# A change to a kernel

A Trainium2 kernel in raw Bass. Each change is traced through the code before it is run; then its result is given, and at the end why.

## The inputs

From the reference program:

~~~python
kernel_name = 'mk_flamingo_gated_d2_seqx_r8_b98d10'
~~~

The reference program's inputs, by name, type and shape:

~~~text
x: float32 [32, 128, 128]
ctx_1024: float32 [32, 128, 128]
g_xattn: float32 [2]
g_ffn: float32 [2]
L0_xattn_Wq: float32 [128, 128]
L0_xattn_bq: float32 [128]
L0_xattn_Wk: float32 [128, 128]
L0_xattn_bk: float32 [128]
L0_xattn_Wv: float32 [128, 128]
L0_xattn_bv: float32 [128]
L0_xattn_Wo: float32 [128, 128]
L0_xattn_bo: float32 [128]
L0_ffn_ln_scale: float32 [128]
L0_ffn_ln_bias: float32 [128]
L0_ffn_attn_w: float32 [128, 128]
L0_ffn_attn_b: float32 [128]
L0_ffn_gate_w: float32 [8, 128]
L0_ffn_w1: float32 [8, 128, 512]
L0_ffn_b1: float32 [8, 512]
L0_ffn_w2: float32 [8, 512, 128]
L0_ffn_b2: float32 [8, 128]
L0_ffn_next_w: float32 [128, 128]
L0_ffn_next_b: float32 [128]
L1_xattn_Wq: float32 [128, 1024]
L1_xattn_Wk: float32 [128, 1024]
L1_xattn_Wv: float32 [128, 1024]
L1_xattn_Wo: float32 [1024, 128]
L1_xattn_bo: float32 [128]
L1_ffn_router_w: float32 [8, 128]
L1_ffn_gate_w: float32 [8, 352, 128]
L1_ffn_up_w: float32 [8, 352, 128]
L1_ffn_down_w: float32 [8, 128, 352]
~~~

## The kernel

This version passes the check below. Parts that the changes do not touch are left out, as marked.

~~~python
from contextlib import ExitStack
import numpy as np
import concourse.bass as bass
from concourse import mybir
ALU = mybir.AluOpType
ACT = mybir.ActivationFunctionType
F32 = mybir.dt.float32
F16 = mybir.dt.float16
BF16 = mybir.dt.bfloat16
I32 = mybir.dt.int32
AX = mybir.AxisListType
P = 128
B = 32
PAIRS = B // 2
H = 16
# ... lines 16 to 32 left out
SPLIT_STEP = SPLIT // (SPLIT_TO - SPLIT_FROM)
ROW = P + 4
def both_products(nc, out, pairs, start=True, stop=True):
    last = None
    for n, (lhsT, rhs) in enumerate(pairs):
        last = nc.tensor.matmul(out, lhsT, rhs, start=start and n == 0, stop=stop and n == len(pairs) - 1,
                                skip_group_check=True)
# ... lines 40 to 42 left out
def prepare(nc, ctx, normed, raw, A, k):
    def sb(name, shape, dt=F32):
        return ctx.enter_context(nc.sbuf_tensor(name, shape, dt))
# ... lines 46 to 51 left out
    k.tg = sb("tg", [P, 4])
# ... lines 53 to 68 left out
    k.M_hi, k.M_lo = k.M[:, 0], k.M[:, 1]
# ... lines 70 to 81 left out
    k.rows_cleared = ctx.enter_context(nc.semaphore("rows_cleared"))
    k.x_landed = ctx.enter_context(nc.semaphore("x_landed"))
    k.ffn0_landed = ctx.enter_context(nc.semaphore("ffn0_landed"))
    k.norms = Norms(nc, normed, k)
    k.pick_strip = k.norms.shared[:, 1, 1].rearrange("p u n -> p (u n)").bitcast(BF16).rearrange("p (j n) -> p j n", j=4)
    k.w_raw = raw.enter_context(nc.sbuf_tensor("w_raw", [P, SPLIT], F32))
    k.wvT = raw.enter_context(nc.sbuf_tensor("wvT", [P, H // 2, P], F32))
    k.wo1 = raw.enter_context(nc.sbuf_tensor("wo1", [P, H // 2, P], F32))
    k.norms.xn = k.w_raw[:, 0:8 * P].rearrange("p (w s u n) -> p w s u n", w=2, s=2, u=2)
    k.late_landed = ctx.enter_context(nc.semaphore("late_landed"))
    k.folded = ctx.enter_context(nc.semaphore("folded"))
    k.M_hi_ready = ctx.enter_context(nc.semaphore("M_hi_ready"))
    k.M_lo_ready = ctx.enter_context(nc.semaphore("M_lo_ready"))
    k.split_landed = ctx.enter_context(nc.semaphore("split_landed"))
    k.first_rows = [ctx.enter_context(nc.semaphore("first_rows_" + name)) for name in ("0", "1", "2")]
    k.second_rows = ctx.enter_context(nc.semaphore("second_rows"))
    k.rows_landed = [ctx.enter_context(nc.semaphore("rows_landed_" + name)) for name in ("even", "odd")]
    k.down_landed = ctx.enter_context(nc.semaphore("down_landed"))
    with ExitStack() as tmp:
        def tb(name, shape, dt=F32):
            return tmp.enter_context(nc.sbuf_tensor(name, shape, dt))
        def sem(name):
            return tmp.enter_context(nc.semaphore(name))
# ... lines 105 to 109 left out
        banks = [tmp.enter_context(nc.psum_tensor(f"setup_bank{n}", [P, 512], F32)) for n in range(7)]
        names = "small_landed g_landed tg_ready zeroed const_ready moved_ready split_hi numbered centred".split()
        small_landed, g_landed, tg_ready, zeroed, const_ready, moved_ready, split_hi, numbered, centred = map(sem, names)
        with nc.Block() as block:
# ... lines 114 to 131 left out
            def _(pool):
# ... lines 133 to 143 left out
                for half in range(2):
                    nc.gpsimd.affine_select(out=k.pick_half[:, :, :], in_=k.pick_half[:, :, :], compare_op=ALU.not_equal,
                                            fill=1.0, base=-HD1 * half, pattern=[[-1, H // 2], [0, P]], channel_multiplier=1)\
                        .then_inc(const_ready, 1)
                    pool.wait_ge(const_ready, 7 + half)
# ... lines 149 to 155 left out
            def _(act):
                act.wait_ge(g_landed, 32)
                nc.scalar.activation(k.tg[:, :], k.gates[:, :], ACT.Tanh).then_inc(tg_ready, 1)
            @block.tensor
            def _(pe):
                pe.wait_ge(const_ready, 2)
                pe.wait_ge(small_landed, 16 * 7)
                for n in range(6):
                    nc.tensor.transpose(banks[n][:, 0:P], small[:, n, :], k.ident[:, :]).then_inc(moved_ready, 1)
                pe.wait_ge(centred, 3)
                nc.tensor.transpose(banks[6][:, 0:E], router_c[:, :], k.ident[0:E, 0:E]).then_inc(moved_ready, 1)
            @block.vector
            def _(dve):
# ... lines 169 to 185 left out
                for n in range(3):
                    dve.wait_ge(moved_ready, n + 1)
                    nc.vector.tensor_copy(k.w0T_hi[:, n, :], banks[n][:, 0:P]).then_inc(split_hi, 1)
                for n in range(3):
                    dve.wait_ge(split_hi, n + 1)
                    nc.vector.tensor_tensor(k.w0T_lo[:, n, :], banks[n][:, 0:P], k.w0T_hi[:, n, :], ALU.subtract).then_inc(split_hi, 1)
                dve.wait_ge(moved_ready, 7)
                dve.wait_ge(tg_ready, 1)
                nc.vector.tensor_scalar(k.wo0[:, :], banks[3][:, 0:P], k.tg[:, 0:1], None, ALU.mult).then_inc(split_hi, 1)
                nc.vector.tensor_copy(k.attn_wT[:, :], banks[4][:, 0:P]).then_inc(split_hi, 1)
                nc.vector.tensor_copy(k.next_wT[:, :], banks[5][:, 0:P]).then_inc(split_hi, 1)
                nc.vector.tensor_copy(k.routerT[:, :], banks[6][:, 0:E]).then_inc(split_hi, 1)
                dve.wait_ge(split_hi, 10)
                dve.wait_ge(zeroed, 9)
def keep_awake(nc, k, bank, count):
    for n in range(count):
        nc.tensor.matmul(bank[:, :], k.pick_half[:, 0, :], k.pick_half[:, 0:4, :].rearrange("p h n -> p (h n)"), start=True, stop=True)
# ... lines 203 to 206 left out
LOADS = 4
FIRST_LOADS = 16 * (2 + 5)
TOKEN_LOADS = 16 * 2 * (LOADS - 1)
def load_tokens(sp, A, k, n, landed):
    some = slice(n * (B // LOADS), (n + 1) * (B // LOADS))
    sp.dma_start(k.x_sb[:, some, 0:P], A["x"][some].rearrange("b t d -> t b d")).then_inc(landed, 16)
    sp.dma_start(k.ctx_sb[:, some, :], A["ctx_1024"][:, some]).then_inc(landed, 16)
def load_weights(nc, sp, A, k):
# ... lines 215 to 219 left out
    for t, name in ((k.wvT, "L1_xattn_Wv"), (k.wo1, "L1_xattn_Wo")):
# ... lines 221 to 238 left out
def load_rows(nc, sp, k, i, landed, before=None):
# ... lines 240 to 247 left out
class Norms:
    def __init__(self, nc, ctx, k):
        def sb(name, shape):
            return ctx.enter_context(nc.sbuf_tensor("n_" + name, shape, F32))
        def sem(name):
            return ctx.enter_context(nc.semaphore("n_" + name))
        self.nc, self.k = nc, k
        self.carrier = sb("carrier", [P, 3])
        self.half = sb("half", [P, 2, 2])
# ... lines 257 to 261 left out
        self.primed, self.bn_done, self.stats_ready, self.var_ready, self.rstd_ready, self.ready = map(
            sem, "primed bn_done stats_ready var_ready rstd_ready ready".split())
    def x(self, n):
        return self.k.x_sb[:, bass.ds(n, 1), 0:P].rearrange("p a n -> p (a n)")
    def prime(self):
        nc = self.nc
        nc.vector.memset(self.half[:, :, :], -0.5).then_inc(self.primed, 1)
        nc.vector.memset(self.carrier[:, 0:2], 0.0).then_inc(self.primed, 1)
    def statistics(self, dve, g, w, wait=True):
        nc = self.nc
        for u in range(2):
            nc.vector.bn_stats(self.bn[:, u, :], self.x(2 * g + u)).then_inc(self.bn_done, 1)
        alone(nc, dve, self.carrier, self.bn_done, 2 * g + 2)
        for u in range(2):
            nc.vector.bn_aggr(self.stats[:, w, u, :], self.bn[:, u, :]).then_inc(self.stats_ready, 1)
        dve.wait_ge(self.stats_ready, 2 * g + 2)
        if wait:
            dve.wait_ge(self.rstd_ready, g - 1)
        nc.vector.tensor_scalar(self.var[:, w, 0, :], self.stats[:, w, :, 1], EPS, None, ALU.add).then_inc(self.var_ready, 1)
        nc.vector.tensor_scalar(self.var[:, w, 1, :], self.stats[:, w, :, 1], 1.0 + EPS, EPS * EPS, ALU.mult, ALU.add).then_inc(self.var_ready, 1)
    def deviations(self, pool, g, w, wait=True):
        pool.wait_ge(self.var_ready, 2 * g + 2)
        if wait:
            pool.wait_ge(self.ready, 4 * (g - 1))
        self.nc.gpsimd.tensor_tensor(self.rstd[:, w, :, :], self.var[:, w, :, :], self.half[:, :, :], ALU.pow).then_inc(self.rstd_ready, 1)
# ... lines 287 to 299 left out
def first_attention(nc, A, k):
# ... lines 301 to 304 left out
    with ExitStack() as ctx:
        def sb(name, shape, dt=F32):
            return ctx.enter_context(nc.sbuf_tensor("l0_" + name, shape, dt))
        def sem(name):
            return ctx.enter_context(nc.semaphore("l0_" + name))
# ... lines 310 to 314 left out
        xn = k.norms.shared[:, 0]
        bias_row = sb("bias_row", [P, P])
        T_hi = sb("T_hi", [P, P], F16)
        T_lo = sb("T_lo", [P, P], F16)
        qk_hi = sb("qk_hi", [P, 2, 2, P], F16)
        qk_lo = sb("qk_lo", [P, 2, 2, P], F16)
        stack = sb("stack", [P, DEEP, 2, 4, P], F16)
        V = sb("V", [P, 2, H, G])
        neg_max = k.norms.shared[:, 1, 0]
        neg_maxT = sb("neg_maxT", [P, P], BF16)
        probs = (k.downT[:, 0:2].rearrange("p c e n -> p (c e n)").rearrange("p (r n) -> p r n", r=R),
                 k.M[:, :, :, :].rearrange("p a h n -> p (a h n)").bitcast(F32).rearrange("p (r n) -> p r n", r=R))
        sums = k.downT[:, 2].rearrange("p e n -> p (e n)")[:, 0:4 * P]
        inv = sb("inv", [P, H])
        heads_out, headsT = (k.norms.shared[:, 0, w, 1, :] for w in range(2))
        a_bank, b_bank = ([ctx.enter_context(nc.psum_tensor(f"l0_{name}{n}", [P, 512], F32)) for n in range(2)] for name in ("a", "b"))
        front_bank, stack_bank, misc_bank, sum_bank = (
            ctx.enter_context(nc.psum_tensor(f"l0_{name}", [P, 512], F32)) for name in ("front", "stack_bank", "misc", "sum_bank"))
        names = ("primed bn_done stats_ready norm_step xn_ready cT_hi_ready cT_ready bias_added T_moved T_hi_ready T_lo_ready qk_done qk_hi_ready "
                 "qk_lo_ready v_done V_ready q_stacked k_stacked stack_q stack_k scored max_ready maxT_moved maxT_ready shifted "
                 "exp_done pv_done sums_ready sums_moved inv_ready heads_ready heads_moved headsT_ready projected x_done tokens_landed w_hi_ready").split()
        (primed, bn_done, stats_ready, norm_step, xn_ready, cT_hi_ready, cT_ready, bias_added, T_moved, T_hi_ready, T_lo_ready, qk_done, qk_hi_ready,
         qk_lo_ready, v_done, V_ready, q_stacked, k_stacked, stack_q, stack_k, scored, max_ready, maxT_moved, maxT_ready, shifted,
         exp_done, pv_done, sums_ready, sums_moved, inv_ready, heads_ready, heads_moved, headsT_ready, projected, x_done, tokens_landed, w_hi_ready) = map(sem, names)
        def row(t, n):
            return t[:, bass.ds(n, 1), 0:P].rearrange("p a n -> p (a n)")
        def every_step(engine, step):
            for n in range(FIRST, DEEP * LOOP[0]):
                step(n, n, lambda ahead, n=n: 0 <= n + ahead < B)
            with engine.Fori(*LOOP) as i:
                for s in range(DEEP):
                    step(DEEP * i + s, DEEP * LOOP[0] + s, lambda ahead: True)
            for n in range(DEEP * LOOP[1], LAST):
                step(n, n, lambda ahead, n=n: 0 <= n + ahead < B)
# ... lines 349 to 358 stand in the diff
                for n in range(1, LOADS):
                    load_tokens(sp, A, k, n, tokens_landed)
                k.ffn0_total = load_weights(nc, sp, A, k)
                for e in range(E):
                    sp.dma_start(k.expert_rows[e * REGION:(e + 1) * REGION, :].rearrange("(j p) w -> p j w", p=P),
                                 k.empty_row[:, :].rearrange("p (a w) -> p a w", a=1).broadcast_to([P, REGION // P, ROW])).then_inc(k.rows_cleared, 16)
            @block.vector
            def _(dve):
                nc.vector.memset(taker[:, :], 0.0).then_inc(primed, 1)
                nc.vector.memset(work[:, :, 2:3], -0.5).then_inc(primed, 1)
                nc.vector.memset(carrier[:, 0:2], 0.0).then_inc(primed, 1)
                nc.vector.memset(work[:, :, 3:4], EPS).then_inc(primed, 1)
# ... lines 371 to 373 left out
                nc.vector.tensor_scalar(bias_row[:, :], k.bo[:, 0, :], k.tg[:, 0:1], None, ALU.mult).then_inc(primed, 1)
                dve.wait_ge(primed, 7)
                def statistics(n, s):
                    if s == B // LOADS:
                        dve.wait_ge(tokens_landed, TOKEN_LOADS)
                    if s >= 2:
                        dve.wait_ge(xn_ready, n - 1)
                    nc.vector.bn_stats(bn[:, s % 2, :], row(k.x_sb, n)).then_inc(bn_done, 1)
                    alone(nc, dve, carrier, bn_done, n + 1)
                    nc.vector.bn_aggr(stats[:, s % 2, :], bn[:, s % 2, :]).then_inc(stats_ready, 1)
                def transposed_lo(n):
                    dve.wait_ge(T_hi_ready, n + 1)
                    nc.vector.tensor_tensor(T_lo[:, :], front_bank[:, 0:P], T_hi[:, :], ALU.subtract).then_inc(T_lo_ready, 1)
                def projected_lo(n, s):
                    dve.wait_ge(qk_hi_ready, 2 * n + 2)
                    for m in range(2):
                        nc.vector.scalar_tensor_tensor(out=qk_lo[:, s % 2, m, :], in0=front_bank[:, (2 + m) * P:(3 + m) * P],
                                                       scalar=k.bias0[:, m:m + 1], in1=qk_hi[:, s % 2, m, :],
                                                       op0=ALU.add, op1=ALU.subtract).then_inc(qk_lo_ready, 1)
                def values(n, s, beside):
# ... lines 394 to 396 left out
                    nc.vector.tensor_tensor(V[:, s % 2, :, 0:D0], front_bank[:, P:2 * P].rearrange("p (h d) -> p h d", h=H),
                                            k.bv0[:, :].rearrange("p (h d) -> p h d", h=H), ALU.add).then_inc(V_ready, 1)
                def maxima(n, s, r):
                    dve.wait_ge(scored, 2 * n + r // 2 + 1)
                    nc.vector.tensor_reduce(neg_max[:, s % 2, G * r:G * r + 4], a_bank[r % 2][:, :].rearrange("p (j n) -> p j n", j=4),
                                            AX.X, ALU.max, negate=True).then_inc(max_ready, 1)
                def maxima_out(n):
                    dve.wait_ge(maxT_moved, n + 1)
                    nc.vector.tensor_copy(neg_maxT[:, :], misc_bank[:, 0:P]).then_inc(maxT_ready, 1)
                def divide(n):
                    O = sum_bank[:, :].rearrange("p (h g) -> p h g", g=G)
# ... lines 408 to 413 left out
                def heads_transposed(n):
                    dve.wait_ge(heads_moved, n + 1)
                    nc.vector.tensor_copy(headsT[:, :], misc_bank[:, P:2 * P]).then_inc(headsT_ready, 1)
                def add_to_x(n):
                    dve.wait_ge(projected, n + 1)
                    dve.wait_ge(bias_added, n + 1)
                    nc.vector.tensor_tensor(row(k.x_sb, n), misc_bank[:, 2 * P:3 * P], row(k.x_sb, n), ALU.add).then_inc(x_done, 1)
                def step(n, s, live):
# ... lines 422 to 431 left out
                    if live(-2):
                        divide(n - 2)
                    if live(1):
                        maxima(n + 1, s + 1, 2)
                    if live(0):
                        values(n, s, live(3))
                    if live(3):
                        projected_lo(n + 3, s + 3)
                    if live(1):
                        maxima(n + 1, s + 1, 3)
                    if live(-2):
                        heads_transposed(n - 2)
# ... lines 444 to 462 stand in the diff
                def step(n, s, live):
                    if not live(5):
                        return
                    b, w = n + 5, (s + 5) % 2
                    pool.wait_ge(stats_ready, b + 1)
                    if s + 5 >= 2:
                        pool.wait_ge(T_moved, b - 1)
                    normalise(nc, pool, stats[:, w, :], row(k.x_sb, b), xn[:, w, 0, :], work[:, w, :], norm_step, 3 * b).then_inc(xn_ready, 1)
                    nc.gpsimd.tensor_copy(row(k.cT_hi, b), row(k.ctx_sb, b)).then_inc(cT_hi_ready, 1)
                    pool.wait_ge(cT_hi_ready, b + 1)
                    nc.gpsimd.tensor_tensor(row(k.cT_lo, b), row(k.ctx_sb, b), row(k.cT_hi, b), ALU.subtract).then_inc(cT_ready, 1)
                    pool.wait_ge(xn_ready, b + 1)
                    nc.gpsimd.tensor_tensor(taker[:, 1:2], taker[:, 0:1], taker[:, 0:1], ALU.add)
                    nc.gpsimd.tensor_tensor(row(k.x_sb, b), row(k.x_sb, b), bias_row[:, :], ALU.add).then_inc(bias_added, 1)
                def split(c):
                    some = bass.ds(c * SPLIT_STEP, SPLIT_STEP)
                    nc.gpsimd.tensor_copy(k.w_hi[:, some], k.w_raw[:, some]).then_inc(w_hi_ready, 1)
                    pool.wait_ge(w_hi_ready, c + 1)
                    nc.gpsimd.tensor_tensor(k.w_lo[:, some], k.w_raw[:, some], k.w_hi[:, some], ALU.subtract)
                for n in range(FIRST, SPLIT_FROM):
                    step(n, n, lambda ahead, n=n: 0 <= n + ahead < B)
                pool.wait_ge(k.split_landed, 16 * 4)
                with pool.Fori(SPLIT_FROM // DEEP, SPLIT_TO // DEEP) as i:
                    for s in range(DEEP):
# ... lines 487 to 494 stand in the diff
                nc.scalar.activation(carrier[:, 2:3], carrier[:, 0:1], ACT.Exp).then_inc(exp_done, R)
                act.wait_ge(k.x_landed, FIRST_LOADS)
                def transposed_hi(n):
                    act.wait_ge(T_moved, n + 1)
                    nc.scalar.activation(T_hi[:, :], front_bank[:, 0:P], ACT.Copy).then_inc(T_hi_ready, 1)
                def projected_hi(n, s):
                    act.wait_ge(qk_done, n + 1)
                    for m in range(2):
                        nc.scalar.activation(qk_hi[:, s % 2, m, :], front_bank[:, (2 + m) * P:(3 + m) * P], ACT.Identity,
                                             bias=k.bias0[:, m:m + 1]).then_inc(qk_hi_ready, 1)
                def stacked(n, s, m, done, ready):
                    act.wait_ge(done, n + 1)
                    nc.scalar.activation(stack[:, s % DEEP, m].rearrange("p j n -> p (j n)"), stack_bank[:, :], ACT.Copy).then_inc(ready, 1)
                def exponentials(n, s, r):
                    act.wait_ge(shifted, 2 * n + r // 2 + 1)
                    nc.scalar.activation(probs[s % 2][:, r, :], b_bank[r % 2][:, :], ACT.Exp, scale=float(D0) ** -0.5).then_inc(exp_done, 1)
                def sums_out(n):
                    act.wait_ge(pv_done, n + 1)
                    nc.scalar.activation(sums[:, :], sum_bank[:, :], ACT.Copy).then_inc(sums_ready, 1)
# ... lines 514 to 517 left out
                    if live(2):
                        stacked(n + 2, s + 2, 0, q_stacked, stack_q)
                    if live(3):
                        projected_hi(n + 3, s + 3)
                    if live(0):
                        for r in (0, 1):
                            exponentials(n, s, r)
                    if live(2):
                        stacked(n + 2, s + 2, 1, k_stacked, stack_k)
                    if live(-1):
                        sums_out(n - 1)
                    if live(4):
                        transposed_hi(n + 4)
                every_step(act, step)
                for n in range(4):
                    act.wait_ge(k.folded, n // 2 + 1)
                    nc.scalar.activation(k.M_hi[:, there(n), :], fold_bank[n][:, :].rearrange("p (h n) -> p h n", h=4), ACT.Identity, scale=k.tg[:, 1:2])\
                        .then_inc(k.M_hi_ready, 1)
            @block.tensor
            def _(pe):
                def transpose(n, s):
                    pe.wait_ge(xn_ready, n + 1)
                    if s >= 1:
                        pe.wait_ge(qk_lo_ready, 2 * n)
                    if s >= 4:
                        pe.wait_ge(V_ready, n - 3)
                    nc.tensor.transpose(front_bank[:, 0:P], xn[:, s % 2, 0, :], k.ident[:, :]).then_inc(T_moved, 1)
                def project(n, beside):
                    if not beside:
                        pe.wait_ge(T_lo_ready, n + 1)
                    pe.wait_ge(cT_ready, n + 1)
                    for m, (hi, lo) in enumerate(((T_hi[:, :], T_lo[:, :]), (row(k.cT_hi, n), row(k.cT_lo, n)))):
                        last = both_products(nc, front_bank[:, (2 + m) * P:(3 + m) * P],
                                             [(v[:, m, :], t) for v, t in ((k.w0T_hi, hi), (k.w0T_lo, hi), (k.w0T_hi, lo))])
                    last.then_inc(qk_done, 1)
                def project_values(n, s, beside):
# ... lines 554 to 558 left out
                    last = both_products(nc, front_bank[:, P:2 * P], [(row(t, n), v[:, 2, :]) for v, t in
                                                                      ((k.w0T_hi, k.cT_hi), (k.w0T_lo, k.cT_hi), (k.w0T_hi, k.cT_lo))])
                    last.then_inc(v_done, 1)
                def stack_up(n, s, m, done):
# ... lines 563 to 566 left out
                    for j in range(4):
                        sel = [k.stack_sel[:, 2 * m + part, 4 * j:4 * j + 4].rearrange("p h c d -> p (h c d)") for part in range(2)]
                        last = both_products(nc, stack_bank[:, j * P:j * P + P], [(sel[0], qk_hi[:, s % 2, m, :]), (sel[1], qk_lo[:, s % 2, m, :])])
                    last.then_inc(done, 1)
                def score_by_query(n, s, unit):
# ... lines 572 to 575 left out
                    for j in range(4):
                        for r in (2 * unit, 2 * unit + 1):
                            rows = slice(G * r, G * r + G)
                            last = nc.tensor.matmul(a_bank[r % 2][:, j * P:j * P + P], stack[rows, s % DEEP, 0, j, :], stack[rows, s % DEEP, 1, j, :],
                                                    start=True, stop=True, tile_position=(G * r, 0))
                    last.then_inc(scored, 1)
                def transpose_maxima(n, s, beside):
# ... lines 583 to 586 left out
                    nc.tensor.transpose(misc_bank[:, 0:P], neg_max[:, s % 2, :], k.ident[:, :]).then_inc(maxT_moved, 1)
                def score_by_key(n, s, unit):
# ... lines 589 to 591 left out
                    for j in range(4):
                        for r in (2 * unit, 2 * unit + 1):
                            rows = slice(G * r, G * r + G)
                            nc.tensor.matmul(b_bank[r % 2][:, j * P:j * P + P], k.pick_strip[rows, j, :], neg_maxT[rows, :],
                                             start=j == 0, stop=False, tile_position=(G * r, 0), skip_group_check=True)
                    for j in range(4):
                        for r in (2 * unit, 2 * unit + 1):
                            rows = slice(G * r, G * r + G)
                            last = nc.tensor.matmul(b_bank[r % 2][:, j * P:j * P + P], stack[rows, s % DEEP, 1, j, :], stack[rows, s % DEEP, 0, j, :],
                                                    start=False, stop=j == 3, tile_position=(G * r, 0), skip_group_check=True)
                    last.then_inc(shifted, 1)
                def weigh(n, s, beside):
# ... lines 604 to 606 left out
                    for j in range(4):
                        for r in range(R):
                            last = nc.tensor.matmul(sum_bank[G * r:G * r + G, j * P:j * P + P], V[:, s % 2, 4 * j + r, :],
                                                    probs[s % 2][:, r, j * P:j * P + P], start=True, stop=True, tile_position=(0, G * r))
                    last.then_inc(pv_done, 1)
                def transpose_sums(n):
                    pe.wait_ge(sums_ready, n + 1)
                    for j in range(4):
                        last = nc.tensor.transpose(sum_bank[:, j * P:j * P + P], sums[:, j * P:j * P + P], k.ident[:, :])
                    last.then_inc(sums_moved, 1)
                def transpose_heads(n, s, beside):
                    pe.wait_ge(heads_ready, n + 1)
                    if not beside and s >= 1:
                        pe.wait_ge(x_done, n)
                    nc.tensor.transpose(misc_bank[:, P:2 * P], heads_out[:, :], k.ident[:, :]).then_inc(heads_moved, 1)
                def project_heads(n):
                    pe.wait_ge(headsT_ready, n + 1)
                    nc.tensor.matmul(misc_bank[:, 2 * P:3 * P], headsT[:, :], k.wo0[:, :], start=True, stop=True).then_inc(projected, 1)
                def fold(u):
                    for t in range(4):
                        for half in range(2):
                            some = slice(HD1 * half, HD1 * half + HD1)
                            last = nc.tensor.matmul(fold_bank[2 * u + half][:, t * P:t * P + P], k.wvT[some, 4 * u + t, :], k.wo1[some, 4 * u + t, :],
                                                    start=True, stop=True, tile_position=(HD1 * half, 0))
                    last.then_inc(k.folded, 1)
                def step(n, s, live):
                    if live(1):
                        score_by_query(n + 1, s + 1, 0)
                    if live(-1):
                        score_by_key(n - 1, s - 1, 1)
                    if live(0):
                        transpose_maxima(n, s, live(1))
                    if live(-2):
                        transpose_sums(n - 2)
                    if isinstance(n, int) and n == B:
                        pe.wait_ge(k.late_landed, 16 * 2)
                        fold(0)
                    if isinstance(n, int) and n == B + 1:
# ... lines 645 to 665 left out
                for n in range(WARM_UP):
                    nc.tensor.matmul(sum_bank[:, :], k.pick_half[:, 0, :], k.pick_half[:, 0:4, :].rearrange("p h n -> p (h n)"),
                                     start=True, stop=True)
                every_step(pe, step)
def first_ffn(nc, A, k, norms):
    with ExitStack() as ctx:
        def sb(name, shape, dt=F32):
            return ctx.enter_context(nc.sbuf_tensor("f0_" + name, shape, dt))
        def sem(name):
            return ctx.enter_context(nc.semaphore("f0_" + name))
        unit = sb("unit", [P, 3])
        znT = sb("znT", [P, 2, 2, 2 * P])
        xaT = sb("xaT", [P, 2 * P])
        hid = sb("hid", [P, H0, 2 * P])
        eoT = sb("eoT", [P, 2 * P])
        outT = sb("outT", [P, 2 * P])
# ... lines 682 to 687 stand in the diff
         hid_done, hid_ready, eo_done, eo_ready, next_done, outT_ready, back_done, x_done) = map(sem, names)
        with nc.Block() as block:
            @block.sync
            def _(sp):
                for c, (c0, rows) in enumerate(CHUNKS):
                    sp.dma_start(k.downT[0:rows, c, :, :].rearrange("p e n -> p (e n)"), A["L1_ffn_down_w"][c0:c0 + rows, :]).then_inc(k.down_landed, 16)
            @block.vector
            def _(dve):
                nc.vector.memset(unit[:, 0:1], 0.0).then_inc(primed, 1)
                nc.vector.memset(unit[:, 2:3], 0.0).then_inc(x_done, 2)
                dve.wait_ge(k.ffn0_landed, k.ffn0_total)
                def transposed(g, w):
                    dve.wait_ge(T_moved, g + 1)
                    nc.vector.tensor_copy(znT[:, w, 0, :], t_bank[:, 0:2 * P]).then_inc(T_ready, 1)
                    nc.vector.tensor_scalar(znT[:, w, 1, :], t_bank[:, 2 * P:4 * P], k.ffn_cols[:, 0:1], k.ffn_cols[:, 1:2],
                                            ALU.mult, ALU.add).then_inc(T_ready, 1)
                def attended(g, w):
                    dve.wait_ge(T_ready, 2 * g + 1)
                    dve.wait_ge(attn_done, g + 1)
                    nc.vector.scalar_tensor_tensor(out=xaT[:, :], in0=attn_bank[:, 0:2 * P], scalar=k.ffn_cols[:, 2:3],
                                                   in1=znT[:, w, 0, :], op0=ALU.add, op1=ALU.add).then_inc(xa_ready, 1)
                def add_to_x(g):
                    dve.wait_ge(back_done, g + 1)
# ... lines 711 to 722 stand in the diff
                        attended(g + 1, w)
                        transposed(g + 2, 1 - w)
                        norms.normalised(dve, g + 3, w)
                        norms.statistics(dve, g + 4, 1 - w)
# ... lines 727 to 734 stand in the diff
            @block.scalar
            def _(act):
                act.wait_ge(primed, 1)
                nc.scalar.activation(unit[:, 1:2], unit[:, 0:1], ACT.Gelu)
                act.wait_ge(k.ffn0_landed, k.ffn0_total)
                def hidden(g, e):
                    for c in range(H0):
                        act.wait_ge(hid_done, H0 * g + c + 1)
                        nc.scalar.activation(hid[:, c, :], hid_bank[c][:, 0:2 * P], ACT.Gelu, bias=k.b1[:, e, c:c + 1])\
                            .then_inc(hid_ready, 1)
                hidden(0, 0)
                with act.Fori(0, 2) as m:
                    for e in range(E):
                        g = m * E + e
                        act.wait_ge(eo_done, g + 1)
                        nc.scalar.activation(eoT[:, :], eo_bank[:, 0:2 * P], ACT.Identity, bias=k.b2[:, e:e + 1]).then_inc(eo_ready, 1)
                        act.wait_ge(next_done, g + 1)
                        nc.scalar.activation(outT[:, :], next_bank[:, 0:2 * P], ACT.Gelu, bias=k.ffn_cols[:, 3:4]).then_inc(outT_ready, 1)
                        hidden(g + 1, (e + 1) % E)
            @block.tensor
            def _(pe):
                pe.wait_ge(k.ffn0_landed, k.ffn0_total)
                def transpose(g, w):
                    pe.wait_ge(norms.ready, 4 * g + 4)
                    for s in range(2):
                        for u in range(2):
                            last = nc.tensor.transpose(t_bank[:, (2 * s + u) * P:(2 * s + u + 1) * P], norms.xn[:, w, s, u, :], k.ident[:, :])
                    last.then_inc(T_moved, 1)
                def attend(g, w, back=True):
# ... lines 764 to 766 left out
                    nc.tensor.matmul(attn_bank[:, 0:2 * P], k.attn_wT[:, :], znT[:, w, 1, :], start=True, stop=True).then_inc(attn_done, 1)
                def first_product(g, e):
                    pe.wait_ge(xa_ready, g + 1)
                    for c in range(H0):
                        nc.tensor.matmul(hid_bank[c][:, 0:2 * P], k.w1[:, e, c * P:c * P + P], xaT[:, :],
# ... lines 772 to 776 left out
                with pe.Fori(0, 2) as m:
                    for e in range(E):
                        g = m * E + e
                        for c in range(H0):
                            pe.wait_ge(hid_ready, H0 * g + c + 1)
                            last = nc.tensor.matmul(eo_bank[:, 0:2 * P], k.w2[:, e, c, :], hid[:, c, :], start=c == 0, stop=c == H0 - 1)
# ... lines 783 to 786 left out
                        nc.tensor.matmul(next_bank[:, 0:2 * P], k.next_wT[:, :], eoT[:, :], start=True, stop=True).then_inc(next_done, 1)
                        first_product(g + 1, (e + 1) % E)
                        pe.wait_ge(outT_ready, g + 1)
                        for u in range(2):
                            last = nc.tensor.transpose(attn_bank[:, (2 + u) * P:(3 + u) * P], outT[:, u * P:u * P + P], k.ident[:, :])
                        last.then_inc(back_done, 1)
def second_attention(nc, k):
    Q = 4
    with ExitStack() as ctx:
        def sb(name, shape, dt=F32):
            return ctx.enter_context(nc.sbuf_tensor("l1_" + name, shape, dt))
        def sem(name):
            return ctx.enter_context(nc.semaphore("l1_" + name))
# ... lines 800 to 825 left out
        before = sb("before", [P, P], BF16)
# ... lines 827 to 846 left out
        tz_bank, qk_bank = (ctx.enter_context(nc.psum_tensor(f"l1_{name}", [P, 512], F32)) for name in ("tz", "qk_bank"))
        a_bank, b_bank, pv_bank = (
            [ctx.enter_context(nc.psum_tensor(f"l1_{name}{n}", [P, 512], F32)) for n in range(2)]
# ... lines 850 to 862 left out
        with nc.Block() as block:
# ... lines 864 to 871 left out
            def _(dve):
                def statistics(n, w):
                    nc.vector.bn_stats(bn[:, w, :], row(k.x_sb, n)).then_inc(bn_done, 1)
                    alone(nc, dve, carrier, bn_done, n + 1)
                    nc.vector.bn_aggr(stats[:, w, :], bn[:, w, :]).then_inc(stats_ready, 1)
# ... lines 877 to 880 left out
                statistics(0, 0)
                statistics(1, 1)
                nc.vector.memset(neg_max[:, :], 0.0).then_inc(primed, 1)
                nc.vector.memset(Z[:, :, :, P:P + 1], 1.0).then_inc(primed, 1)
                nc.vector.tensor_scalar(bias_row[:, :], k.bo[:, 1, :], k.tg[:, 1:2], None, ALU.mult).then_inc(primed, 1)
# ... lines 886 to 892 left out
                def maxima(n, u):
                    dve.wait_ge(scored, 2 * n + u + 1)
                    for half in range(2):
                        at = HD1 * half + Q * u
                        nc.vector.tensor_reduce(neg_max[:, at:at + Q], a_bank[half][:, :].rearrange("p (t n) -> p t n", t=Q),
                                                AX.X, ALU.max, negate=True).then_inc(max_ready, 1)
                def maxima_out(n):
                    dve.wait_ge(maxT_moved, n + 1)
                    nc.vector.tensor_copy(neg_maxT[:, :], a_bank[0][:, 0:P]).then_inc(maxT_ready, 1)
# ... lines 902 to 978 left out
                def step(n, u, route=None, first=False):
# ... lines 980 to 988 left out
                    statistics(n + 2, u)
# ... lines 990 to 1135 left out
            def _(act):
# ... lines 1137 to 1149 left out
                def exponentials(n, u, half):
                    act.wait_ge(shifted, 2 * n + u + 1)
                    at = 2 * Q * u + Q * half
                    nc.scalar.activation(probs[:, at:at + Q, :].rearrange("p h n -> p (h n)"), b_bank[half][:, :], ACT.Exp,
                                         scale=float(HD1) ** -0.5).then_inc(exp_done, 1)
# ... lines 1155 to 1167 left out
                with act.Fori(0, PAIRS) as i:
                    for u in range(2):
# ... lines 1170 to 1181 left out
                        for half in range(2):
                            exponentials(n, 1, half)
# ... lines 1184 to 1193 left out
            def _(pe):
                pe.wait_ge(primed, 6)
                def transpose(n, w, wait=True):
                    pe.wait_ge(xn_ready, n + 1)
                    if wait:
                        pe.wait_ge(Z_ready, Q * n - Q + 2)
                    nc.tensor.transpose(tz_bank[:, 0:P], xn[:, w, :], k.ident[:, :]).then_inc(T_moved, 1)
                def project(n, m, u, wait=True):
                    if u == 0:
                        pe.wait_ge(T_lo_ready, n + 1)
                    if wait:
# ... lines 1205 to 1210 left out
                def project_context(n, w, q):
# ... lines 1212 to 1215 left out
                    last = both_products(nc, tz_bank[:, :],
                                         [(row(c, n), m[:, Q * q:Q * q + Q, :].rearrange("p h n -> p (h n)"))
                                          for c, m in ((k.cT_hi, k.M_hi), (k.cT_hi, k.M_lo), (k.cT_lo, k.M_hi))])
                    last.then_inc(z_done, 1)
                def score_by_query(n, w, u, wait=True):
# ... lines 1221 to 1223 left out
                    elif wait:
                        pe.wait_ge(maxT_ready, n)
                    for t in range(Q):
                        for half, some in enumerate(HALVES):
                            last = nc.tensor.matmul(a_bank[half][:, t * P:t * P + P], qk_hi[some, w, 0, Q * u + t, :],
                                                    qk_hi[some, w, 1, Q * u + t, :], start=True, stop=True,
                                                    tile_position=(HD1 * half, 0))
                    last.then_inc(scored, 1)
                def transpose_maxima(n):
                    pe.wait_ge(max_ready, 4 * n + 4)
                    nc.tensor.transpose(a_bank[0][:, 0:P], neg_max[:, :], k.ident[:, :]).then_inc(maxT_moved, 1)
                def score_by_key(n, w, u):
# ... lines 1236 to 1239 left out
                    for t in range(Q):
                        for half, some in enumerate(HALVES):
                            nc.tensor.matmul(b_bank[half][:, t * P:t * P + P], k.pick_half[some, Q * u + t, :], neg_maxT[some, :],
                                             start=t == 0, stop=False, tile_position=(HD1 * half, 0), skip_group_check=True)
                    for key, query in ((qk_hi, qk_hi), (qk_lo, qk_hi), (qk_hi, qk_lo)):
                        for t in range(Q):
                            for half, some in enumerate(HALVES):
                                last = nc.tensor.matmul(b_bank[half][:, t * P:t * P + P], key[some, w, 1, Q * u + t, :], query[some, w, 0, Q * u + t, :],
                                                        start=False, stop=query is qk_lo and t == Q - 1, tile_position=(HD1 * half, 0), skip_group_check=True)
# ... lines 1249 to 1277 left out
                transpose(0, 0, wait=False)
                for u in range(2):
                    for m in range(2):
                        project(0, m, u, wait=u or m)
# ... lines 1282 to 1285 left out
                        last = both_products(nc, tz_bank[:, :],
                                             [(row(c, 0), v[:, Q * (2 * u + m):Q * (2 * u + m) + Q, :].rearrange("p h n -> p (h n)"))
                                              for c, v in ((k.cT_hi, k.M_hi), (k.cT_hi, k.M_lo), (k.cT_lo, k.M_hi))])
                        last.then_inc(z_done, 1)
                    score_by_query(0, 0, u, wait=False)
                pe.wait_ge(Z_ready, Q)
                transpose(1, 1, wait=False)
# ... lines 1293 to 1329 left out
                keep_awake(nc, k, b_bank[0], 10)
# ... lines 1331 to 1333 left out
                keep_awake(nc, k, b_bank[0], 2)
                route_logits(PAIRS - 1)
                keep_awake(nc, k, b_bank[0], 5)
                route_ranks(PAIRS - 1)
                keep_awake(nc, k, b_bank[0], 4)
                pe.wait_ge(slots_ready, PAIRS)
                keep_awake(nc, k, b_bank[0], 15)
                pe.wait_ge(ends_ready, 5)
                pe.wait_ge(scattered, 16 * B)
                keep_awake(nc, k, b_bank[0], 12)
def second_ffn(nc, k, out):
# ... lines 1345 to 1348 left out
    with ExitStack() as ctx:
        def sb(name, shape, dt=F32):
            return ctx.enter_context(nc.sbuf_tensor("f1_" + name, shape, dt))
        def sem(name):
            return ctx.enter_context(nc.semaphore("f1_" + name))
# ... lines 1354 to 1360 left out
        half = sb("half", [P, U])
# ... lines 1362 to 1372 left out
        t_bank, out_bank, *bank = [ctx.enter_context(nc.psum_tensor(f"f1_bank{n}", [P, 512], F32)) for n in range(8)]
        gate_bank, up_bank, hT_bank = bank[0:2], bank[2:4], bank[4:6]
        first_bank = (t_bank, *hT_bank)
# ... lines 1376 to 1392 left out
        with nc.Block() as block:
# ... lines 1394 to 1402 left out
            def _(dve):
                nc.vector.memset(carrier[:, 0:2], 0.0).then_inc(primed, 1)
                nc.vector.memset(half[:, :], -0.5).then_inc(primed, 1)
# ... lines 1406 to 1416 left out
                def variances(i, p, wait=True):
# ... lines 1418 to 1421 left out
                    if wait:
# ... lines 1423 to 1433 left out
                def transposed_lo(i, p):
                    dve.wait_ge(T_hi_ready, U * i + U)
                    nc.vector.tensor_tensor(T_lo[:, p, :], t_bank[:, 0:U * P], T_hi[:, p, :], ALU.subtract).then_inc(T_lo_ready, U)
# ... lines 1437 to 1443 left out
                def results(i, v, half_i, p):
# ... lines 1445 to 1449 left out
                    nc.vector.scalar_tensor_tensor(out=result[:, p, v, :], in0=out_bank[:, 0:P], scalar=k.tg[:, 3:4],
# ... lines 1451 to 1473 left out
                variances(1, 1, wait=False)
# ... lines 1475 to 1479 left out
            def _(pool):
# ... lines 1481 to 1483 left out
                def deviation(i, p, wait=True):
                    pool.wait_ge(var_ready, 2 * U * (i + 1))
                    if wait:
                        pool.wait_ge(hn_ready, U * (i - 1))
                    nc.gpsimd.tensor_tensor(rstd[:, p, :], var[:, p, :], half[:, :], ALU.pow).then_inc(rstd_done, U)
                    pool.wait_ge(rstd_done, U * (i + 1))
                    nc.gpsimd.tensor_tensor(shift[:, p, :], neg_mean[:, p, :], rstd[:, p, :], ALU.mult).then_inc(rstd_ready, U)
                def first_deviation(v):
                    pool.wait_ge(var_ready, 2 * v + 2)
                    nc.gpsimd.tensor_tensor(rstd[:, 0, v:v + 1], var[:, 0, v:v + 1], half[:, v:v + 1], ALU.pow).then_inc(rstd_done, 1)
# ... lines 1494 to 1510 left out
                deviation(1, 1, wait=False)
# ... lines 1512 to 1515 left out
            def _(act):
                act.wait_ge(primed, 2)
                nc.scalar.activation(carrier[:, 2:3], carrier[:, 0:1], ACT.Silu)
                def normalised(i, v, p):
                    act.wait_ge(rstd_ready, U * i + v + 1)
                    nc.scalar.activation(hn[:, v, :], row(U * i + v), ACT.Identity, bias=shift[:, p, v:v + 1],
                                         scale=rstd[:, p, v:v + 1]).then_inc(hn_ready, 1)
                def transposed_hi(i, p):
                    act.wait_ge(T_moved, U * i + U)
                    nc.scalar.activation(T_hi[:, p, :], t_bank[:, 0:U * P], ACT.Copy).then_inc(T_hi_ready, U)
# ... lines 1526 to 1556 left out
            def _(pe):
# ... lines 1558 to 1561 left out
                def transpose(i):
                    pe.wait_ge(hn_ready, U * i + U)
                    for v in range(U):
                        last = nc.tensor.transpose(t_bank[:, v * P:v * P + P], hn[:, v, :], k.ident[:, :])
# ... lines 1566 to 1569 left out
                def first_products(i, v, p, e, need):
# ... lines 1571 to 1574 left out
                    for hi, lo, bank, done in ((k.gate_hi, k.gate_lo, gate_bank, gate_done), (k.up_hi, k.up_lo, up_bank, up_done)):
                        weights = [t[:, bass.ds(e, 1), :].rearrange("p a n -> p (a n)") for t in (hi, lo)]
                        both_products(nc, bank[w][:, 0:I1], [(T[0], weights[0]), (T[0], weights[1]), (T[1], weights[0])]).then_inc(done, 1)
# ... lines 1578 to 1606 left out
                        if v == 2 and begins:
                            transpose(i + 1)
                pe.wait_ge(k.down_landed, 16 * len(CHUNKS))
                keep_awake(nc, k, out_bank, 4)
                pe.wait_ge(var_ready, 2)
                keep_awake(nc, k, out_bank, 5)
                pe.wait_ge(zeroed, 2)
                for v in range(U):
                    first_transpose(v)
                    keep_awake(nc, k, out_bank, 1)
                every_step(pe, step)
def build(nc, A, out):
    with ExitStack() as ctx:
        k = Setup()
        with ExitStack() as normed:
            with ExitStack() as raw:
                prepare(nc, ctx, normed, raw, A, k)
                first_attention(nc, A, k)
                first_ffn(nc, A, k, k.norms)
        second_attention(nc, k)
        second_ffn(nc, k, out.rearrange("b t d -> (b t) d"))
_NAMES = ['x', 'ctx_1024', 'g_xattn', 'g_ffn', 'L0_xattn_Wq', 'L0_xattn_bq', 'L0_xattn_Wk', 'L0_xattn_bk', 'L0_xattn_Wv',
          'L0_xattn_bv', 'L0_xattn_Wo', 'L0_xattn_bo', 'L0_ffn_ln_scale', 'L0_ffn_ln_bias', 'L0_ffn_attn_w', 'L0_ffn_attn_b',
          'L0_ffn_w1', 'L0_ffn_b1', 'L0_ffn_w2', 'L0_ffn_b2', 'L0_ffn_next_w', 'L0_ffn_next_b', 'L1_xattn_Wq', 'L1_xattn_Wk',
          'L1_xattn_Wv', 'L1_xattn_Wo', 'L1_xattn_bo', 'L1_ffn_router_w', 'L1_ffn_gate_w', 'L1_ffn_up_w', 'L1_ffn_down_w']
def kernel(**inputs):
    import concourse.bacc as bacc
    from concourse.bass_utils import run_bass_kernel_spmd
    nc = bacc.Bacc("TRN2", target_bir_lowering=False, num_devices=1)
    arrays, A = {}, {}
    laid_out = {"ctx_1024": lambda a: a.transpose(2, 0, 1),
                "L1_xattn_Wv": lambda a: a.T,
# ... lines 1639 to 1650 left out
~~~

## The check

Each version is built for the chip and then run in the instruction-level simulator with its race detector on. The run must end, and the outputs must be finite and agree with the reference within bounds. A version can fail by a data race, a semaphore race, a deadlock, NaN or inf, wrong values, a read of memory that it has not written, or a refusal by the build. The simulator fills memory that was never written with NaN and refuses most reads of bytes that still belong to an earlier tile.

## Change 1, to the kernel above

~~~diff
--- before.py
+++ after.py
@@ -349,10 +349,11 @@
         fold_bank = (*a_bank, stack_bank, front_bank)
         def there(n):
             return slice(4 * n, 4 * n + 4)
-        def folded_lo(dve, n):
+        def folded_lo(dve, n, bank=fold_bank):
             dve.wait_ge(k.M_hi_ready, n + 1)
-            nc.vector.scalar_tensor_tensor(out=k.M_lo[:, there(n), :], in0=fold_bank[n][:, :].rearrange("p (h n) -> p h n", h=4), scalar=k.tg[:, 1:2],
+            nc.vector.scalar_tensor_tensor(out=k.M_lo[:, there(n), :], in0=bank[n][:, :].rearrange("p (h n) -> p h n", h=4), scalar=k.tg[:, 1:2],
                                            in1=k.M_hi[:, there(n), :], op0=ALU.mult, op1=ALU.subtract).then_inc(k.M_lo_ready, 1)
+        k.folded_lo = folded_lo
         with nc.Block() as block:
             @block.sync
             def _(sp):
@@ -444,19 +445,18 @@
                     if live(5):
                         statistics(n + 5, s + 5)
                     if isinstance(n, int):
+                        if n == 0:
+                            k.norms.prime()
                         if n in (B - 4, B - 3):
+                            dve.wait_ge(k.norms.primed, 2)
                             k.norms.statistics(dve, n - B + 4, n - B + 4, wait=False)
                         if n in (B - 2, B - 1):
                             k.norms.normalised(dve, n - B + 2, n - B + 2)
-                        if n == B + 1:
-                            folded_lo(dve, 0)
-                        if n == B + 2:
-                            folded_lo(dve, 1)
-                k.norms.prime()
-                dve.wait_ge(k.norms.primed, 2)
+                        if n in (B - 1, B):
+                            k.norms.statistics(dve, n - B + 3, (n - B + 3) % 2)
+                        if n > B:
+                            k.folded_lo(dve, n - B - 1)
                 every_step(dve, step)
-                for n in range(2, 4):
-                    folded_lo(dve, n)
             @block.gpsimd
             def _(pool):
                 pool.wait_ge(primed, 7)
@@ -487,8 +487,8 @@
                         step(DEEP * i + s, DEEP + s, lambda ahead: True)
                         split(DEEP * i + s - SPLIT_FROM)
                 pool.wait_ge(k.norms.primed, 2)
-                for g in range(2):
-                    k.norms.deviations(pool, g, g, wait=False)
+                for g in range(4):
+                    k.norms.deviations(pool, g, g % 2, wait=g > 1)
             @block.scalar
             def _(act):
                 act.wait_ge(primed, 4)
@@ -682,6 +682,7 @@
         bank = [ctx.enter_context(nc.psum_tensor(f"f0_bank{n}", [P, 512], F32)) for n in range(8)]
         t_bank, attn_bank, eo_bank, next_bank = bank[2], bank[3], bank[6], bank[7]
         hid_bank = (bank[0], bank[1], bank[4], bank[5])
+        fold_bank = (bank[0], bank[1], bank[5], bank[4])
         names = ("primed T_moved T_ready attn_done xa_ready "
                  "hid_done hid_ready eo_done eo_ready next_done outT_ready back_done x_done").split()
         (primed, T_moved, T_ready, attn_done, xa_ready,
@@ -711,12 +712,12 @@
                     for u in range(2):
                         nc.vector.scalar_tensor_tensor(out=norms.x(2 * g + u), in0=attn_bank[:, (2 + u) * P:(3 + u) * P], scalar=k.tg[:, 2:3],
                                                        in1=norms.x(2 * g + u), op0=ALU.mult, op1=ALU.add).then_inc(x_done, 1)
-                norms.statistics(dve, 2, 0)
+                k.folded_lo(dve, 2, fold_bank)
                 transposed(0, 0)
+                k.folded_lo(dve, 3, fold_bank)
                 attended(0, 0)
                 transposed(1, 1)
                 norms.normalised(dve, 2, 0)
-                norms.statistics(dve, 3, 1)
                 with dve.Fori(0, 2) as m:
                     for e in range(E):
                         g, w = m * E + e, 1 - e % 2
@@ -727,8 +728,6 @@
                         add_to_x(g)
             @block.gpsimd
             def _(pool):
-                norms.deviations(pool, 2, 0)
-                norms.deviations(pool, 3, 1)
                 with pool.Fori(0, 2) as m:
                     for e in range(E):
                         norms.deviations(pool, m * E + e + 4, e % 2)
~~~

### Trace

1. The diff, hunk by hunk.
   - `folded_lo` gains `bank=fold_bank`, reads `bank[n]`, and is published as `k.folded_lo`.
   - The vector `step` runs `k.norms.prime()` at n == 0. It waits on `k.norms.primed` at B-4 and B-3, takes `statistics` for g = 2 and 3 at n = B-1 and B, and calls `k.folded_lo(dve, n - B - 1)` for n > B. The tail `folded_lo` 2 and 3 leaves the block.
   - Pool runs `deviations` for g = 0..3 in the first attention.
   - `first_ffn` gets `fold_bank = (bank[0], bank[1], bank[5], bank[4])`.
   - The ffn vector prologue loses statistics 2 and 3 and gains `k.folded_lo(dve, 2, fold_bank)` and `k.folded_lo(dve, 3, fold_bank)`.
   - The ffn Pool prologue loses deviations 2 and 3.

2. Is n == 0 ever a Python integer in the vector program? `every_step` unrolls `range(FIRST, DEEP * LOOP[0])`, then loops with every `live` true. Inside the loop `live(-2)` is taken as true, so `divide(n - 2)` needs n ≥ 2 and the loop starts at DEEP*LOOP[0] ≥ 2. Steps 28 to 32 are unrolled too. FIRST is not printed, but `live(5)` work for batch 0 falls at n = -5, so 0 lies in the prologue. `prime` is issued once and makes `primed` 2, which also releases Pool's `pool.wait_ge(k.norms.primed, 2)`. That closes.

3. Can statistics(2, 0) overwrite something live? At n = B-4 and B-3 groups 0 and 1 give `bn_done` 4, `stats_ready` 4 and `var_ready` 4. At B-2 and B-1 `normalised` 0 and 1 run on the same vector queue, the second ahead of statistics(2) in the step text. Statistics(2) then takes `bn_done` to 6 and `stats_ready` to 6, and waits `rstd_ready` ≥ 1 before rewriting `var[:, 0]`. Pool's deviations(0) read that slot and its increment is what meets the wait. Statistics(3) waits `rstd_ready` ≥ 2, which guards slot 1.

4. Is Pool able to supply them without a cycle? deviations(0) and (1) need `var_ready` 2 and 4, set by step B-3. deviations(2) waits `var_ready` 6 and `ready` 4. Statistics(2) sets the former without needing deviations(2). deviations(3) waits `var_ready` 8 and `ready` 8. The increments inside `normalised` are in omitted lines, but Pool's wait 4*(g-1) and the transpose's `4 * g + 4` give four per group, so 8 follows normalised(1) at B-1. Pool blocks on nothing that depends on its own later work.

5. Are the x rows for groups 2 and 3 final by then? They are batches 4 to 7. At n = B-1 the vector queue has long passed their residual add, and the Fori steps already waited on later work. The rows are written in place and not touched again until `add_to_x` in the ffn. No stale read.

6. Does the ffn still find its state? `normalised(dve, 2, 0)` needs rstd for g = 2, produced before the block boundary. The loop at g = 0 calls statistics(4), which waits `rstd_ready` ≥ 3, already 4. Pool's loop begins with deviations(4, 0), waiting `var_ready` ≥ 10, reached after statistics(4), and `ready` ≥ 12, reached by normalised(2). The sequence continues from the same counts as before.

7. `n > B`: at B+1 it calls chunk 0 and at B+2 chunk 1, as the old pair of tests did. LAST is not printed, so whether a B+3 exists cannot be settled here. Chunks 2 and 3 are moved to the ffn.

8. Do the ffn bank handles name the same physical banks? First attention allocates a0, a1, b0, b1, front, stack_bank, misc, sum_bank: positions 0 to 7. Its `fold_bank` is (a0, a1, stack, front) = positions 0, 1, 5, 4. The ffn allocates bank0 to bank7 afresh once those are released, and its tuple picks 0, 1, 5, 4. The addresses agree if allocation is in order. Each tensor is 512 F32, one 2 KiB bank, so eight fill PSUM in both functions.

9. Can the ffn overwrite banks 4 and 5 before the reads? PE's first prologue writes go to `t_bank` = bank 2 and `attn_bank` = bank 3. `hid_bank[2]` and `hid_bank[3]` are banks 4 and 5, written by `first_product` after `pe.wait_ge(xa_ready, g + 1)`. That increment comes from `attended(0, 0)`, behind both fold reads on the vector queue, which the Trainium skill describes as strict FIFO. No bank is shared by TensorE and VectorE at once.

10. Are the other operands of chunk 2 ready? `M_hi_ready` reaches 4 through the scalar engine's tail loop in the first attention, so the waits for 3 and 4 are met. One PSUM input, `k.tg` and `M_hi` in SBUF are legal for VectorE.

11. Who writes bank 5 under the name the moved read uses? The data come from `fold(u)`: `nc.tensor.matmul(fold_bank[2 * u + half][...]...)`, with u = 1 writing `l0_stack_bank` and `l0_front`. Those tensors leave with first_attention's `ExitStack`. In first_ffn the read is of `f0_bank5` and then `f0_bank4`, fresh `nc.psum_tensor` allocations. `folded_lo(2, ...)` is the vector engine's first work after its ffn0 wait, and no printed ffn instruction has written either bank by then. The first ffn writer of both is `first_product`, which step 9 places after the reads.

12. Does the chip itself lose the data? The Trainium skill's PSUM page says data persist, so silicon would read the old sums. The check is stricter: it refuses most reads of bytes that still belong to an earlier tile. Bank 5 at that moment holds l0_stack_bank's product and the reader is `f0_bank5`. The SBUF reuse of `probs` over `k.M` and of `norms.xn` over `k.w_raw` is by views of one live tensor. This read instead crosses an allocation.

13. Weighing: the statistics and Pool moves keep their counts, and the bank order against PE is held by `xa_ready`. The remaining fault is the read of `f0_bank5` ahead of any write under that name, met on every schedule at the start of first_ffn. If the simulator tracked only physical bytes, it would see properly ordered data and the version would go through. The stated rule points to a refusal, so the forecast is a read of another tile's data.

Verdict before the run: it reads memory that it has not written, or goes out of bounds (chance of passing: 36 in 100).

### Result

The version read memory that it had not written, or went out of bounds.

~~~text
RuntimeError: Attempt to read data for psum tensor f0_bank5 (id: 21) accessed memory that's potentially conflicting with
  - l0_stack_bank (line 332, 
~~~

## Trying a fix

Steps 11 to 13 found this fault: `f0_bank5` (id 21) is the reader, from `k.folded_lo(dve, 2, fold_bank)`; `l0_stack_bank`, at line 332 of the cut message, is the owner. The next call repeats it between `f0_bank4` and `l0_front`, so both tensors must outlive `first_attention`.

~~~diff
--- before.py
+++ after.py
@@ -329,6 +329,6 @@
         heads_out, headsT = (k.norms.shared[:, 0, w, 1, :] for w in range(2))
         a_bank, b_bank = ([ctx.enter_context(nc.psum_tensor(f"l0_{name}{n}", [P, 512], F32)) for n in range(2)] for name in ("a", "b"))
-        front_bank, stack_bank, misc_bank, sum_bank = (
-            ctx.enter_context(nc.psum_tensor(f"l0_{name}", [P, 512], F32)) for name in ("front", "stack_bank", "misc", "sum_bank"))
+        front_bank, stack_bank = k.fold_banks
+        misc_bank, sum_bank = (ctx.enter_context(nc.psum_tensor(f"l0_{name}", [P, 512], F32)) for name in ("misc", "sum_bank"))
         names = ("primed bn_done stats_ready norm_step xn_ready cT_hi_ready cT_ready bias_added T_moved T_hi_ready T_lo_ready qk_done qk_hi_ready "
                  "qk_lo_ready v_done V_ready q_stacked k_stacked stack_q stack_k scored max_ready maxT_moved maxT_ready shifted "
@@ -680,5 +680,6 @@
         eoT = sb("eoT", [P, 2 * P])
         outT = sb("outT", [P, 2 * P])
-        bank = [ctx.enter_context(nc.psum_tensor(f"f0_bank{n}", [P, 512], F32)) for n in range(8)]
+        bank = [ctx.enter_context(nc.psum_tensor(f"f0_bank{n}", [P, 512], F32)) for n in range(6)]
+        bank[4:4] = k.fold_banks
         t_bank, attn_bank, eo_bank, next_bank = bank[2], bank[3], bank[6], bank[7]
         hid_bank = (bank[0], bank[1], bank[4], bank[5])
@@ -1621,4 +1622,5 @@
             with ExitStack() as raw:
                 prepare(nc, ctx, normed, raw, A, k)
+                k.fold_banks = [raw.enter_context(nc.psum_tensor(f"l0_{name}", [P, 512], F32)) for name in ("front", "stack_bank")]
                 first_attention(nc, A, k)
                 first_ffn(nc, A, k, k.norms)
~~~

Both late reads now use the very tensors that `fold(1)` wrote, and `first_product` overwrites them only after `xa_ready`. The bank total stays eight: two held in `raw` plus six local in each function, allocated after the seven setup banks are released. `bank[4:4]` keeps every index in the ffn. The remaining risk is a second fault that the refused read hid, such as a semaphore race in the moved statistics; their counts close in the trace, so passing is likely. Chance of passing: 85 in 100.

The patched version passed the check.

The run confirms that the whole check passes with two banks held in `raw`; it was not run on a chip. It removes what the check refused: both fold reads name the tensors that `fold(1)` wrote, and no part of the change is given up. The instructions and their waits stay the same, and only the ownership and the placement of the banks change. On a chip the patch therefore likely does what the refused version would have done: it quiets the check, and it ends the reliance on two allocations falling on the same bank. No run tested the second read's mending alone. In the cause, "line 332 of the cut message" should read: 332 is the source line given for `l0_stack_bank`.

## Why change 1 failed

The rule comes from the check's wording: most reads of bytes that still belong to an earlier tile are refused, even where the data and the order of events would hold. Before the change, `folded_lo` 2 and 3 ran inside the first attention's block, under the names that `fold(1)` had written.

Only the checker objects, likely: by allocation order the banks coincide, no printed line overwrites them in between, and the Trainium skill's PSUM page states that PSUM data persist within a process. Not run on a chip.

The trace in hindsight. The forecast was right. Step 11 decided it, by asking who wrote the bytes under the name being read, and step 12 applied the check's rule. The result settles step 13's doubt: the simulator tracks not physical bytes alone, but also which tensor they belong to. It also supports step 8's position 5, which had been conditional on allocation in order; position 4 was not reached, since the run stopped first. Step 7 left `LAST` open, and step 4 rested partly on the left-out body of `normalised` for four `ready` increments per group; the message reports neither. The patched version leaves the moved statistics and deviations as they are, and it passed the check.

To carry over. When a read of a result in SBUF or PSUM is moved past the end of the scope that allocated it, check that the same live tensor is used by writer and reader; most reads through a new tensor at the same bytes, before anything is written under the new name, are refused even where the data and the ordering would hold.
